# A change to a kernel

A Trainium2 kernel in raw Bass. Each change is traced through the code before it is run; then its result is given, and at the end why.

## The inputs

The reference program's inputs, by name, type and shape:

~~~text
L0_attn_a_x: float32 [1, 2048, 128]
L0_attn_a_w_qkv: float32 [384, 128]
L0_attn_a_w_swiglu: float32 [256, 128]
L0_attn_a_w_out: float32 [128, 128]
L0_attn_b_Wq: float32 [128, 128]
L0_attn_b_bq: float32 [128]
L0_attn_b_Wk: float32 [128, 128]
L0_attn_b_bk: float32 [128]
L0_attn_b_Wv: float32 [128, 128]
L0_attn_b_bv: float32 [128]
L0_attn_b_Wp: float32 [8, 8]
L0_ffn_ln1_w: float32 [2, 128]
L0_ffn_ln1_b: float32 [2, 128]
L0_ffn_ln2_w: float32 [2, 128]
L0_ffn_ln2_b: float32 [2, 128]
L0_ffn_wq: float32 [2, 128, 128]
L0_ffn_wk: float32 [2, 128, 128]
L0_ffn_wv: float32 [2, 128, 128]
L0_ffn_wo: float32 [2, 128, 128]
L0_ffn_bq: float32 [2, 128]
L0_ffn_bk: float32 [2, 128]
L0_ffn_bv: float32 [2, 128]
L0_ffn_bo: float32 [2, 128]
L0_ffn_gate_w: float32 [2, 128, 8]
L0_ffn_gate_b: float32 [2, 8]
L0_ffn_e_w1: float32 [2, 8, 128, 512]
L0_ffn_e_b1: float32 [2, 8, 512]
L0_ffn_e_w2: float32 [2, 8, 512, 128]
L0_ffn_e_b2: float32 [2, 8, 128]
~~~

## The kernel

This version passes the check below. Parts that the changes do not touch are left out, as marked.

~~~python
import numpy as np
import concourse.bass as bass
from concourse import mybir
from contextlib import ExitStack
F32 = mybir.dt.float32
BF16 = mybir.dt.bfloat16
I32 = mybir.dt.int32
ALU = mybir.AluOpType
ACT = mybir.ActivationFunctionType
AXIS_X = mybir.AxisListType.X
P = 128
D = 128
S = 2048
TILES = S // P
CH = 512
CHUNKS = S // CH
TPC = CH // P
HEADS, HD = 16, 8
QUAD = 4
QUADS = HEADS // QUAD
E, FF = 8, 512
FB = FF // P
# ... lines 23 to 28 left out
Q_PARTS = [0, 0, 1, 1, 0, 2]
K_PARTS = [0, 1, 0, 1, 2, 0]
STACK = len(Q_PARTS) * HD
SHIFT_ROW = 64
# ... lines 33 to 35 left out
N_VEC = E_B1 + E * FB
class Steps:
    def __init__(self, engine, sem, base=0):
        self.engine, self.sem, self.base, self.n = engine, sem, base, 0
    def __call__(self, instruction):
        self.n += 1
        instruction.then_inc(self.sem, 1)
        self.engine.wait_ge(self.sem, self.base + self.n)
def token_tiles(i, n=TPC):
    return bass.ds(i * n, n)
class Memory:
    def phase_semaphores(self):
        self.previous, self.current = self.current, []
        def sem(name):
            if name not in self.named:
                self.named[name] = self.ctx.enter_context(self.nc.semaphore(name))
            self.current.append(self.named[name])
            return self.named[name]
# ... lines 54 to 57 left out
    def __init__(self, nc, ctx, ins):
        self.nc, self.ctx, self.named, self.current, self.previous = nc, ctx, {}, [], []
        def sb(name, shape, dt=F32):
            return ctx.enter_context(nc.sbuf_tensor(name, shape, dt))
# ... lines 62 to 64 left out
        self.mean = sb("mean", [P, TILES])
        self.rstd = sb("rstd", [P, TILES])
        self.ident = sb("ident", [P, P])
# ... lines 68 to 70 left out
        self.upto = sb("upto", [P, P])
# ... lines 72 to 78 left out
        self.w_att = sb("w_att", [P, LAYERS, 4, D])
        self.bv = sb("bv_rows", [P, LAYERS + 1, D])
        self.bo = sb("bo_rows", [P, LAYERS, D])
        self.w_b = sb("w_b", [P, 3, D])
        self.mix = sb("mix", [P, P])
        self.gate_w = sb("gate_w", [P, LAYERS, E])
        self.gate_b = sb("gate_b", [P, LAYERS, E])
        self.b2 = sb("b2", [E, LAYERS, D])
        self.w1 = sb("w1", [P, E, FF])
        self.w2 = sb("w2", [P, E, FB, D])
        self.q_stack = sb("q_stack", [P, CHUNKS, QUAD, CH], BF16)
        self.k_scan = sb("k_scan", [P, QUAD, S], BF16)
        self.k_stack = sb("k_stack", [P, QUAD, S], BF16)
        self.v_all = sb("v_all", [P, TILES, D])
        self.v_quad = sb("v_quad", [P, TILES, QUAD, 32])
        self.ids_int = sb("ids_int", [1, TOPK], I32)
        self.expert_weights_in = ctx.enter_context(nc.semaphore("expert_weights_in"))
        self.q_dram = nc.dram_tensor("q_parts", [STACK, HEADS, S], BF16, kind="Internal").ap()
        self.k_dram = nc.dram_tensor("k_parts", [STACK, HEADS, S], BF16, kind="Internal").ap()
        self.o_dram = nc.dram_tensor("attended", [HEADS, 32, S], F32, kind="Internal").ap()
def set_up(nc, m, n):
    ins = m.ins
    with ExitStack() as ctx:
        raw = ctx.enter_context(nc.sbuf_tensor("raw_weights", [P, 6, D], F32))
        rows = ctx.enter_context(nc.sbuf_tensor("vector_rows", [N_VEC, D], F32))
        ps = ctx.enter_context(nc.psum_tensor("setup_ps", [P, 2, 512], F32))
        sem = m.phase_semaphores()
        raw_in, turned, rest_in, built = sem("s_raw_in"), sem("s_turned"), sem("s_rest_in"), sem("s_built")
        mix_zero, v_zero = sem("s_mix_zero"), sem("s_v_zero")
        block = ctx.enter_context(nc.Block())
        def layer_rows(name, at):
            return rows[at:at + LAYERS, :], ins["L0_ffn_" + name]
        @block.sync
        def _(sp):
            loads = [(raw[:, 0:3, :], ins["L0_attn_a_w_qkv"].rearrange("(g p) d -> p g d", p=P)),
                     (raw[:, 3:5, :], ins["L0_attn_a_w_swiglu"].rearrange("(g p) d -> p g d", p=P)),
                     (raw[:, 5, :], ins["L0_attn_a_w_out"]),
                     layer_rows("ln1_w", LN1_W), layer_rows("ln1_b", LN1_B), layer_rows("ln2_w", LN2_W),
                     layer_rows("ln2_b", LN2_B), layer_rows("bq", BQ), layer_rows("bk", BK),
                     (rows[B_BQ:B_BQ + 1, :], ins["L0_attn_b_bq"].rearrange("(a d) -> a d", a=1)),
                     (rows[B_BK:B_BK + 1, :], ins["L0_attn_b_bk"].rearrange("(a d) -> a d", a=1)),
                     (rows[E_B1:N_VEC, :], ins["L0_ffn_e_b1"][0].rearrange("e (i p) -> (e i) p", p=P))]
            for dst, src in loads:
                sp.dma_start(dst, src).then_inc(raw_in, 16)
            rest = [(m.x[:, :, :], ins["L0_attn_a_x"][0].rearrange("(t p) d -> p t d", p=P))]
# ... lines 124 to 134 left out
            for dst, src in rest:
                sp.dma_start(dst, src).then_inc(rest_in, 16)
            sp.wait_ge(mix_zero, 1)
            for h in range(HEADS):
                sp.dma_start(m.mix[HD * h:HD * h + HD, HD * h:HD * h + HD], ins["L0_attn_b_Wp"]).then_inc(rest_in, 16)
# ... lines 140 to 144 left out
            sp.wait_ge(rest_in, 16 * (len(rest) + HEADS))
        @block.gpsimd
        def _(pool):
            m.clear_previous(pool)
            nc.gpsimd.memset(m.ident[:, :], 0.0).then_inc(built, 1)
# ... lines 150 to 152 left out
            nc.gpsimd.memset(m.upto[:, :], 1.0).then_inc(built, 1)
# ... lines 154 to 171 left out
        def _(dve):
            nc.vector.memset(m.mix[:, :], 0.0).then_inc(mix_zero, 1)
            nc.vector.memset(m.q_stack[:, :, :, :].bitcast(F32), 0.0).then_inc(mix_zero, 1)
            for stack in (m.k_scan, m.k_stack):
                nc.vector.memset(stack[:, :, :].bitcast(F32), 0.0).then_inc(mix_zero, 1)
            dve.wait_ge(mix_zero, 4)
            nc.vector.memset(m.k_stack[SHIFT_ROW:SHIFT_ROW + 1, :, :], 1.0)
        @block.tensor
        def _(pe):
            pe.wait_ge(built, 7)
            pe.wait_ge(raw_in, 16 * 12)
            for g in range(6):
                nc.tensor.transpose(ps[:, g // 4, (g % 4) * P:(g % 4 + 1) * P], raw[:, g, :], m.ident[:, :])\
                    .then_inc(turned, 1)
            nc.tensor.transpose(ps[:, 1, 256:256 + N_VEC], rows[:, :], m.ident[0:N_VEC, 0:N_VEC]).then_inc(turned, 1)
        @block.scalar
        def _(act):
            act.wait_ge(turned, 7)
            nc.scalar.activation(m.w_qkv[:, :], ps[:, 0, 0:3 * P], ACT.Copy)
            nc.scalar.activation(m.w_swiglu[:, 0:P], ps[:, 0, 3 * P:4 * P], ACT.Copy)
            nc.scalar.activation(m.w_swiglu[:, P:2 * P], ps[:, 1, 0:P], ACT.Copy)
            nc.scalar.activation(m.w_out[:, :], ps[:, 1, P:2 * P], ACT.Copy)
            nc.scalar.activation(m.vecs[:, :], ps[:, 1, 256:256 + N_VEC], ACT.Copy)
# ... lines 195 to 207 left out
        last = nc.vector.bn_stats(st[:, t, :], src[:, t, :])
# ... lines 209 to 213 left out
        last = nc.vector.tensor_scalar(dst[:, t, :], src[:, t, :], m.mean[:, t:t + 1], m.rstd[:, t:t + 1],
                                       ALU.subtract, ALU.mult)
    step(last)
def stage_a(nc, m, n):
    with ExitStack() as ctx:
        def sb(name, shape, dt=F32):
            return ctx.enter_context(nc.sbuf_tensor(name + n, shape, dt))
        sem = m.phase_semaphores()
# ... lines 222 to 227 left out
        hn = sb("a_hn", [P, TPC, D])
# ... lines 229 to 239 left out
        ps_turn = ctx.enter_context(nc.psum_tensor("a_ps_turn" + n, [P, CH], F32))
        ps_sum = ctx.enter_context(nc.psum_tensor("a_ps_sum" + n, [P, TPC, 2 * D], F32))
        ps_out = ctx.enter_context(nc.psum_tensor("a_ps_out" + n, [P, TPC, D], F32))
        hn_ready, turned, turn_copied = sem("a_hn_ready"), sem("a_turned"), sem("a_turn_copied")
# ... lines 244 to 246 left out
        ug_ready, out_ready, dve_steps = sem("a_ug_ready"), sem("a_out_ready"), sem("a_dve_steps")
        var_ready, rstd_ready = sem("a_var_ready"), sem("a_rstd_ready")
        block = ctx.enter_context(nc.Block())
        uv = ps_qkv[:, 0:2, :].rearrange("p b (t f) -> p (b t) f", t=2)
        @block.vector
        def _(dve):
# ... lines 253 to 264 left out
            with dve.Fori(0, CHUNKS) as i:
# ... lines 266 to 277 left out
                nc.vector.tensor_tensor(tmp8[:, 1, :], tmp8[:, 1, :], tmp8[:, 2, :], ALU.add).then_inc(var_ready, 1)
                dve.wait_ge(rstd_ready, i + 3)
                nc.vector.tensor_scalar(tmp8[:, 5, :], tmp8[:, 4, :], -1.0, None, ALU.mult).then_inc(scales_ready, 1)
# ... lines 281 to 284 left out
                nc.vector.tensor_scalar(eq[:, :, :], eq[:, :, :], 1.0, None, ALU.add).then_inc(sums_in, 1)
# ... lines 286 to 290 left out
                nc.vector.tensor_tensor(y[:, :, :], ps_sum[:, :, D:2 * D], den[:, :, :], ALU.mult).then_inc(y_ready, 1)
# ... lines 292 to 299 left out
                nc.vector.tensor_tensor(ug[:, :, :], eg[:, :, :], uv[:, :, 0:D], ALU.mult).then_inc(ug_ready, 1)
# ... lines 301 to 306 left out
        def _(pool):
            m.clear_previous(pool)
            inverse_root(nc, pool, m, m.rstd[:, :], tmp[:, 0, :], var_ready, rstd_ready, 1)
            inverse_root(nc, pool, m, rh[:, :], tmp[:, 0, :], var_ready, rstd_ready, 2)
            with pool.Fori(0, CHUNKS) as i:
                inverse_root(nc, pool, m, tmp8[:, 4, :], tmp8[:, 1, :], var_ready, rstd_ready, i + 3)
        @block.tensor
        def _(pe):
            with pe.Fori(0, CHUNKS) as i:
                pe.wait_ge(hn_ready, i + 1)
                for r in range(TPC):
                    last = nc.tensor.transpose(ps_turn[:, r * P:(r + 1) * P], hn[:, r, :], m.ident[:, :])
                last.then_inc(turned, 1)
# ... lines 320 to 332 left out
                last.then_inc(turned, 1)
# ... lines 334 to 341 left out
                last.then_inc(turned, 1)
# ... lines 343 to 347 left out
        @block.scalar
        def _(act):
            with act.Fori(0, CHUNKS) as i:
                act.wait_ge(turned, 3 * i + 1)
                nc.scalar.activation(hn_t[:, :], ps_turn[:, :], ACT.Copy).then_inc(turn_copied, 1)
                act.wait_ge(scales_ready, i + 1)
                for r in range(TPC):
                    nc.scalar.activation(wkv[:, r, 0:D], ps_qkv[:, r, D:2 * D], ACT.Exp,
                                         scale=tmp8[:, 4, 2 * r + 1:2 * r + 2])
                    last = nc.scalar.activation(eq[:, r, :], ps_qkv[:, r, 0:D], ACT.Exp,
                                                scale=tmp8[:, 5, 2 * r:2 * r + 1])
                last.then_inc(exps_ready, 1)
                act.wait_ge(turned, 3 * i + 2)
                nc.scalar.activation(y_t[:, :], ps_turn[:, :], ACT.Copy).then_inc(turn_copied, 1)
                act.wait_ge(neg_ready, i + 1)
                nc.scalar.activation(eg[:, :, :], eg[:, :, :], ACT.Exp).then_inc(gate_ready, 1)
                act.wait_ge(turned, 3 * i + 3)
                nc.scalar.activation(g_t[:, :], ps_turn[:, :], ACT.Copy).then_inc(turn_copied, 1)
def project_qkv(nc, m, n, first=None, layer=None):
    mixing = layer is None
    src = m.x if mixing else m.z
    with ExitStack() as ctx:
        def sb(name, shape, dt=F32):
            return ctx.enter_context(nc.sbuf_tensor(name + n, shape, dt))
# ... lines 372 to 404 stand in the diff
            if first:
# ... lines 406 to 537 stand in the diff
    scans = sum(x[0] == "scan" for x in order)
    units = QUAD * sum(blocks)
    before = [QUAD * sum(blocks[:c]) for c in range(CHUNKS)]
    def unit(c, kb, j):
        return before[c] + kb * QUAD + j
    def previous(u, ring):
        return u - ring if u >= ring else u + ring * ((units - 1 - u) // ring) - units
    with ExitStack() as ctx:
        def sb(name, shape, dt=F32):
# ... lines 547 to 557 stand in the diff
                                                                    "h_valued"))
        drained, neg_ready, neg_turned, v_in = (sem(s) for s in ("h_drained_", "h_neg_ready", "h_neg_turned", "h_v_in"))
        q_in = [sem(f"h_q_in{c}") for c in range(CHUNKS)]
        scan_in = [sem(f"h_scan_in{c}") for c in range(CHUNKS)]
        k_in = [sem(f"h_k_in{c}") for c in range(CHUNKS)]
        rows_in = [sem(f"h_rows_in{c}") for c in range(CHUNKS)]
        out_done = [sem(f"h_out_done{c}") for c in range(2)]
        block = ctx.enter_context(nc.Block())
        def cols(c):
            return slice(c * CH, (c + 1) * CH)
        @block.tensor
        def _(pe):
            def scan(q, a, c, j, t, p, width):
                if (j, t, p) == (0, 0, 0):
# ... lines 572 to 588 stand in the diff
                                                m.hide_right[:, :], start=False, stop=True)
                last.then_inc(scanned, 1)
            def scores(q, c, kb, j):
                u = unit(c, kb, j)
                if j == 0 and kb == 0:
                    pe.wait_ge(rows_in[c], 64 * (q + 1))
                if j == 0 and kb % TPC == 0:
                    pe.wait_ge(k_in[kb // TPC], 16 * (q + 1))
                pe.wait_ge(exped, units * (q + 1) + previous(u, RING_S) + 1)
                off = max(0, kb - TPC * c) * P if causal else 0
                diag = causal and kb >= TPC * c
                last = nc.tensor.matmul(ps_scores[:, u % RING_S, off:CH], m.k_stack[:, j, kb * P:(kb + 1) * P],
                                        m.q_stack[:, c, j, off:CH], start=True, stop=not diag)
                if diag:
                    last = nc.tensor.matmul(ps_scores[:, u % RING_S, off:off + P], m.ident_bf[:, :],
                                            m.hide_left[:, :], start=False, stop=True)
                last.then_inc(scored, 1)
            def values(q, c, kb):
                if kb == 0:
                    pe.wait_ge(drained, CHUNKS * q + c)
                if kb % TPC == 0:
                    pe.wait_ge(v_in, CHUNKS * q + kb // TPC + 1)
                pe.wait_ge(exped, units * (q + 1) + unit(c, kb, QUAD - 1) + 1)
                off = max(0, kb - TPC * c) * P if causal else 0
                for j in range(QUAD):
                    nc.tensor.matmul(ps_values[32 * j:32 * j + 32, off:CH], m.v_quad[:, kb, j, :],
                                     probs[:, unit(c, kb, j) % RING_P, off:CH],
                                     start=kb == 0, stop=kb == blocks[c] - 1).then_inc(valued, 1)
# ... lines 617 to 625 left out
            pe.sem_inc(valued, units)
            piece = [0]
            run(0, first, 0)
            with pe.Fori(0, QUADS - 1) as q:
                run(q, order, q * scans + scans_first)
            run(QUADS - 1, order_last, (QUADS - 1) * scans + scans_first)
        @block.scalar
        def _(act):
            act.sem_inc(exped, units)
            def run(q, steps):
                for s in steps:
                    if s[0] == "scores":
                        c, kb, j = s[1:]
                        u = unit(c, kb, j)
                        off = max(0, kb - TPC * c) * P if causal else 0
                        act.wait_ge(scored, units * q + u + 1)
                        act.wait_ge(valued, units * (q + 1) + previous(u, RING_P) + 1)
                        nc.scalar.activation(probs[:, u % RING_P, off:CH], ps_scores[:, u % RING_S, off:CH], ACT.Exp,
                                             scale=SOFTMAX_SCALE).then_inc(exped, 1)
            with act.Fori(0, QUADS - 1) as q:
                run(q, order)
            run(QUADS - 1, order_last)
        @block.vector
        def _(dve):
            nc.vector.memset(negated[:, :], 0.0).then_inc(neg_ready, 1)
            dve.wait_ge(neg_ready, 1)
            def run(q, steps, a, r):
# ... lines 653 to 659 stand in the diff
                                             AXIS_X).then_inc(reduced, 1)
                        a = a + 1
# ... lines 662 to 670 stand in the diff
                                                    ALU.mult).then_inc(neg_ready, 1)
                        dve.wait_ge(neg_ready, r + 2)
                        if c >= 2:
                            dve.wait_ge(rows_in[c - 2], 64 * (own + 1))
                        elif not (isinstance(own, int) and own == 0):
                            dve.wait_ge(rows_in[c + 2], 64 * own)
                        nc.vector.transpose(neg_rows[:, c % 2, :], negated[:, :]).then_inc(neg_turned, 1)
                        dve.wait_ge(neg_turned, r + 1)
                        r = r + 1
                    elif s[0] == "drain":
                        c = s[1]
                        dve.wait_ge(valued, units * (q + 1) + unit(c, blocks[c] - 1, QUAD - 1) + 1)
                        dve.wait_ge(out_done[c % 2], 16 * (2 * q + c // 2))
                        nc.vector.tensor_copy(drained_sb[:, c % 2, :], ps_values[:, :]).then_inc(drained, 1)
            piece = [0]
            ahead = sum(x[0] == "rows" for x in first)
            run(0, first, 0, 0)
            with dve.Fori(0, QUADS - 1) as q:
                run(q, order, q * scans + scans_first, q * CHUNKS + ahead)
            run(QUADS - 1, order_last, (QUADS - 1) * scans + scans_first, (QUADS - 1) * CHUNKS + ahead)
        @block.gpsimd
        def _(pool):
            m.clear_previous(pool)
            def copy_values(q, i):
                nc.gpsimd.tensor_copy(m.v_quad[:, TPC * i:TPC * (i + 1), :, 0:HD],
                                      m.v_all[:, TPC * i:TPC * (i + 1), bass.ds(q * (QUAD * HD), QUAD * HD)]
                                      .rearrange("p k (j d) -> p k j d", d=HD)).then_inc(v_in, 1)
            for i in range(CHUNKS):
                copy_values(0, i)
            with pool.Fori(0, QUADS - 1) as q:
                for i in range(CHUNKS):
                    pool.wait_ge(valued, units * (q + 1) + unit(CHUNKS - 1, TPC * i + TPC - 1, QUAD - 1) + 1)
                    copy_values(q + 1, i)
        @block.sync
        def _(sp):
            def load(dst, dram, q, c, sem_):
                at = dst[0:STACK, c, :, :] if dst is m.q_stack else dst[0:STACK, :, cols(c)]
                sp.dma_start(at, dram[:, bass.ds(q * QUAD, QUAD), cols(c)]).then_inc(sem_, 16)
            def run(q, steps, a, r, reload):
                for s in steps:
                    if s[0] == "scan":
                        a = a + 1
                    elif s[0] == "rows":
                        c = s[1]
                        r = r + 1
                        sp.wait_ge(neg_turned, r)
                        rows = m.q_stack[SHIFT_ROW:SHIFT_ROW + 1, c, :, :]\
# ... lines 718 to 721 left out
                        if reload and c == CHUNKS - 1:
                            sp.wait_ge(scanned, a)
                            for k in range(CHUNKS):
                                load(m.k_scan, m.k_dram, q + 1, k, scan_in[k])
                    elif s[0] == "scores" and reload and s[3] == QUAD - 1:
                        c, kb = s[1:3]
                        if kb == blocks[c] - 1:
                            sp.wait_ge(scored, units * q + unit(c, kb, QUAD - 1) + 1)
                            load(m.q_stack, m.q_dram, q + 1, c, q_in[c])
                        if c == CHUNKS - 1 and kb % TPC == TPC - 1:
                            sp.wait_ge(scored, units * q + unit(c, kb, QUAD - 1) + 1)
                            load(m.k_stack, m.k_dram, q + 1, kb // TPC, k_in[kb // TPC])
                    elif s[0] == "drain":
                        c = s[1]
                        sp.wait_ge(drained, CHUNKS * q + c + 1)
                        sp.dma_start(m.o_dram[bass.ds(q * QUAD, QUAD), :, cols(c)], drained_sb[:, c % 2, :])\
# ... lines 738 to 743 left out
            ahead = sum(x[0] == "rows" for x in first)
# ... lines 745 to 748 left out
            for half in range(2):
                sp.wait_ge(out_done[half], 16 * QUADS * CHUNKS // 2)
def finish_attention(nc, m, n, layer=None):
    dst = m.x if layer is None else m.z
    with ExitStack() as ctx:
        def sb(name, shape, dt=F32):
            return ctx.enter_context(nc.sbuf_tensor(name + n, shape, dt))
        sem = m.phase_semaphores()
# ... lines 757 to 760 left out
        y_ready, projected, dve_steps = sem("f_y_ready"), sem("f_projected"), sem("f_dve_steps")
        block = ctx.enter_context(nc.Block())
        @block.gpsimd
        def _(pool):
            m.clear_previous(pool)
        @block.sync
        def _(sp):
            for c in range(CHUNKS):
                q = slice(c * CH, (c + 1) * CH)
                sp.dma_start(y[:, c, :], m.o_dram[:, 0:HD, q]).then_inc(loaded[c], 16)
                sp.dma_start(sums[:, c, :], m.o_dram[:, HD:HD + 1, q].broadcast_to([HEADS, HD, CH]))\
                    .then_inc(loaded[c], 16)
        @block.vector
        def _(dve):
            step = Steps(dve, dve_steps)
            for c in range(CHUNKS):
                dve.wait_ge(loaded[c], 32)
                step(nc.vector.reciprocal(sums[:, c, :], sums[:, c, :]))
                nc.vector.tensor_tensor(y[:, c, :], y[:, c, :], sums[:, c, :], ALU.mult).then_inc(y_ready, 1)
            for c in range(CHUNKS):
                tiles = dst[:, c * TPC:(c + 1) * TPC, :]
                if layer is not None:
                    step(nc.vector.tensor_tensor(tiles, tiles, m.bo[:, layer:layer + 1, :]
                                                 .broadcast_to([P, TPC, D]), ALU.add))
                dve.wait_ge(projected, c + 1)
                step(nc.vector.tensor_tensor(tiles, tiles, ps[:, c, :, :], ALU.add))
        @block.tensor
        def _(pe):
            right = m.ident[:, :] if layer is None else m.w_att[:, layer, 3, :]
            for c in range(CHUNKS):
                pe.wait_ge(y_ready, c + 1)
                for r in range(TPC):
                    last = nc.tensor.matmul(ps[:, c, r, :], y[:, c, r * P:(r + 1) * P], right, start=True, stop=True)
                last.then_inc(projected, 1)
def top2(nc, step, t, logits, rank):
    full = list(logits.shape)
# ... lines 797 to 822 left out
def experts(nc, m, n, layer, last):
    by_token = layer == 0
    n_exp = E if by_token else TOPK
    with ExitStack() as ctx:
        def sb(name, shape, dt=F32):
            return ctx.enter_context(nc.sbuf_tensor(name + n, shape, dt))
        sem = m.phase_semaphores()
        st = sb("e_st", [P, TILES, 6])
        tmp = sb("e_tmp", [P, 3, TILES])
        hn = sb("e_hn", [P, TPC, D])
        h_t = sb("e_h_t", [P, CH])
# ... lines 834 to 847 left out
        ps_turn = ctx.enter_context(nc.psum_tensor("e_ps_turn" + n, [P, CH], F32))
# ... lines 849 to 851 left out
        hn_ready, turned, h_ready, logits_ready = (sem(s) for s in ("e_hn_ready", "e_turned", "e_h_ready", "e_logits"))
# ... lines 853 to 855 left out
        dve_steps, weights_in, summed, mean_ready = (sem(s) for s in ("e_dve", "e_weights_in", "e_summed", "e_mean"))
        pair_ready, pair_spread = sem("e_pair_ready"), sem("e_pair_spread")
        block = ctx.enter_context(nc.Block())
# ... lines 859 to 861 left out
        full = [P, TPC, E]
        var_ready, rstd_ready = sem("e_var_ready"), sem("e_rstd_ready")
        @block.gpsimd
        def _(pool):
            m.clear_previous(pool)
            inverse_root(nc, pool, m, m.rstd[:, :], tmp[:, 0, :], var_ready, rstd_ready, 1)
        @block.vector
        def _(dve):
            step = Steps(dve, dve_steps)
            token_stats(nc, step, m.z, st, m, tmp, var_ready, rstd_ready, 1)
            def normalise_chunk(i):
                for r in range(TPC):
                    at = bass.ds(i * TPC + r, 1)
                    last_ = nc.vector.tensor_scalar(hn[:, r:r + 1, :], m.z[:, at, :], m.mean[:, at], m.rstd[:, at],
                                                    ALU.subtract, ALU.mult)
                last_.then_inc(hn_ready, 1)
# ... lines 878 to 901 left out
            with dve.Fori(0, CHUNKS) as i:
# ... lines 903 to 918 left out
                for e in range(n_exp):
# ... lines 920 to 922 left out
                    for r in range(TPC):
                        at = bass.ds(i * TPC + r, 1)
# ... lines 925 to 934 left out
        def _(pe):
# ... lines 936 to 994 left out
        def _(act):
# ... lines 996 to 1005 left out
            with act.Fori(0, CHUNKS) as i:
# ... lines 1007 to 1013 left out
                def gelu(e):
                    for b in range(FB):
# ... lines 1016 to 1018 left out
                        bias = m.vecs[:, E_B1 + FB * e + b:E_B1 + FB * e + b + 1] if by_token else b1[:, e, b:b + 1]
# ... lines 1020 to 1026 left out
        if not by_token:
            @block.sync
            def _(sp):
                sp.wait_ge(pair_ready, 1)
                for k in range(TOPK):
                    e = sp.value_load(m.ids_int[0:1, k:k + 1], min_val=0, max_val=E - 1)
                    one = bass.ds(e, 1)
                    sp.dma_start(w1[:, k, :], m.ins["L0_ffn_e_w1"][layer, one].rearrange("e p f -> (e p) f"))\
                        .then_inc(weights_in, 16)
                    sp.dma_start(w2[:, k, :, :], m.ins["L0_ffn_e_w2"][layer, one]
                                 .rearrange("e (i p) d -> p (e i) d", p=P)).then_inc(weights_in, 16)
                    sp.dma_start(b1[:, k, :], m.ins["L0_ffn_e_b1"][layer, one].rearrange("e (i p) -> p (e i)", p=P),
                                 allow_slow_non_contiguous=True)\
                        .then_inc(weights_in, 16)
                sp.wait_ge(weights_in, 16 * 3 * TOPK)
def write_out(nc, m, out):
    with ExitStack() as ctx:
        written = ctx.enter_context(nc.semaphore("written"))
        block = ctx.enter_context(nc.Block())
        @block.sync
        def _(sp):
            sp.dma_start(out[0].rearrange("(t p) d -> p t d", p=P), m.x[:, :, :]).then_inc(written, 16)
            sp.wait_ge(written, 16)
# ... lines 1050 to 1052 left out
        project_qkv(nc, m, tag, first=layer == 0, layer=layer)
        attention_heads(nc, m, tag, causal=True)
        finish_attention(nc, m, tag, layer)
        experts(nc, m, tag, layer, last=layer == LAYERS - 1)
# ... lines 1057 to 1067 left out
def kernel(**inputs):
# ... lines 1069 to 1072 left out
    for name, value in inputs.items():
        a = np.ascontiguousarray(value)
        arrays["in_" + name] = a
        ins[name] = nc.dram_tensor("in_" + name, a.shape, mybir.dt.from_np(a.dtype), kind="ExternalInput").ap()
# ... lines 1077 to 1080 left out
~~~

## The check

Each version is built for the chip and then run in the instruction-level simulator with its race detector on. The run must end, and the outputs must be finite and agree with the reference within bounds. A version can fail by a data race, a semaphore race, a deadlock, NaN or inf, wrong values, a read of memory that it has not written, or a refusal by the build. The simulator fills memory that was never written with NaN and refuses most reads of bytes that still belong to an earlier tile.

## Change 1, to the kernel above

~~~diff
--- before.py
+++ after.py
@@ -372,33 +372,52 @@
         sem = m.phase_semaphores()
         st = sb("p_st", [P, TILES, 6])
         tmp = sb("p_tmp", [P, 3, TILES])
-        hn = sb("p_hn", [P, TPC, D])
-        h_t = sb("p_h_t", [P, CH])
+        hn = sb("p_hn", [P, 2, TPC, D])
+        h_t = sb("p_h_t", [P, 2, CH])
         raw = sb("p_raw", [P, 2, CH])
-        full = sb("p_full", [P, 2, CH])
-        parts = sb("p_parts", [P, 2, 3, CH], BF16)
+        rest = sb("p_rest", [P, 2, CH])
+        parts = sb("p_parts", [P, 2, 2, 3, CH], BF16)
         ps_turn = ctx.enter_context(nc.psum_tensor("p_ps_turn" + n, [P, CH], F32))
-        ps_qk = ctx.enter_context(nc.psum_tensor("p_ps_qk" + n, [P, 2, CH], F32))
+        ps_qk = ctx.enter_context(nc.psum_tensor("p_ps_qk" + n, [P, 2, 2, CH], F32))
         ps_mixed = ctx.enter_context(nc.psum_tensor("p_ps_mixed" + n, [P, 2, CH], F32))
         ps_v = ctx.enter_context(nc.psum_tensor("p_ps_v" + n, [P, TPC, D], F32))
         hn_ready, turned, h_ready = sem("p_hn_ready"), sem("p_turned"), sem("p_h_ready")
         qk_ready, raw_ready, mixed = sem("p_qk_ready"), sem("p_raw_ready"), sem("p_mixed")
-        v_ready, full_ready, high_ready = sem("p_v_ready"), sem("p_full_ready"), sem("p_high_ready")
+        v_ready, high_ready = sem("p_v_ready"), sem("p_high_ready")
         rest_ready, mid_ready, low_ready = sem("p_rest_ready"), sem("p_mid_ready"), sem("p_low_ready")
-        v_kept, written, dve_steps = sem("p_v_kept"), sem("p_written"), sem("p_dve_steps")
+        v_kept, dve_steps = sem("p_v_kept"), sem("p_dve_steps")
+        written = [[sem(f"p_written{k}{slot}") for slot in range(2)] for k in range(2)]
+        var_ready, rstd_ready = sem("p_var_ready"), sem("p_rstd_ready")
         block = ctx.enter_context(nc.Block())
         weights = [m.w_b[:, i, :] if mixing else m.w_att[:, layer, i, :] for i in range(3)]
         bias = [m.vecs[:, c:c + 1] for c in ((B_BQ, B_BK) if mixing else (BQ + layer, BK + layer))]
         bv = m.bv[:, LAYERS if mixing else layer, :]
-        ps_last = ps_mixed if mixing else ps_qk
-        writes = 2 * len(Q_PARTS)
         norms = 2 if first else 1
-        var_ready, rstd_ready = sem("p_var_ready"), sem("p_rstd_ready")
+        def projected(c, k):
+            return ps_mixed[:, k, :] if mixing else ps_qk[:, c % 2, k, :]
+        def write_parts(engine, c, k):
+            dram, parts_of = ((m.q_dram, Q_PARTS), (m.k_dram, K_PARTS))[k]
+            engine.wait_ge(high_ready, 2 * c + k + 1)
+            engine.wait_ge(mid_ready, 2 * c + k + 1)
+            engine.wait_ge(low_ready, 2 * c + k + 1)
+            for g, part in enumerate(parts_of):
+                dst = dram[g * HD:(g + 1) * HD, :, c * CH:(c + 1) * CH].rearrange("d h q -> h d q")
+                engine.dma_start(dst, parts[:, c % 2, k, part, :]).then_inc(written[k][c % 2], 16)
         @block.gpsimd
         def _(pool):
             m.clear_previous(pool)
             for k in range(norms):
                 inverse_root(nc, pool, m, m.rstd[:, :], tmp[:, 0, :], var_ready, rstd_ready, k + 1)
+            for c in range(CHUNKS):
+                write_parts(pool, c, 1)
+            for slot in range(2):
+                pool.wait_ge(written[1][slot], 16 * len(K_PARTS) * CHUNKS // 2)
+        @block.sync
+        def _(sp):
+            for c in range(CHUNKS):
+                write_parts(sp, c, 0)
+            for slot in range(2):
+                sp.wait_ge(written[0][slot], 16 * len(Q_PARTS) * CHUNKS // 2)
         @block.vector
         def _(dve):
             step = Steps(dve, dve_steps)
@@ -406,132 +425,178 @@
                 token_stats(nc, step, m.x, st, m, tmp, var_ready, rstd_ready, 1)
                 normalise(nc, step, m.z, m.x, m)
             token_stats(nc, step, src, st, m, tmp, var_ready, rstd_ready, norms)
-            with dve.Fori(0, CHUNKS) as i:
-                for r in range(TPC):
-                    at = bass.ds(i * TPC + r, 1)
-                    last = nc.vector.tensor_scalar(hn[:, r:r + 1, :], src[:, at, :], m.mean[:, at], m.rstd[:, at],
-                                                   ALU.subtract, ALU.mult)
+            def normalise_chunk(c):
+                if c >= 2:
+                    dve.wait_ge(turned, c - 1)
+                for r in range(TPC):
+                    t = c * TPC + r
+                    last = nc.vector.tensor_scalar(hn[:, c % 2, r, :], src[:, t, :], m.mean[:, t:t + 1],
+                                                   m.rstd[:, t:t + 1], ALU.subtract, ALU.mult)
                 last.then_inc(hn_ready, 1)
+            normalise_chunk(0)
+            normalise_chunk(1)
+            for c in range(CHUNKS):
                 if mixing:
-                    dve.wait_ge(qk_ready, 2 * i + 2)
                     for k in range(2):
-                        nc.vector.tensor_scalar(raw[:, k, :], ps_qk[:, k, :], bias[k], None, ALU.add)\
+                        dve.wait_ge(qk_ready, 2 * c + k + 1)
+                        nc.vector.tensor_scalar(raw[:, k, :], ps_qk[:, c % 2, k, :], bias[k], None, ALU.add)\
                             .then_inc(raw_ready, 1)
-                    dve.wait_ge(mixed, 2 * i + 2)
-                else:
-                    dve.wait_ge(qk_ready, 2 * i + 2)
+                dve.wait_ge(v_ready, c + 1)
+                nc.vector.tensor_tensor(m.v_all[:, c * TPC:(c + 1) * TPC, :], ps_v[:, :, :],
+                                        bv.unsqueeze(1).broadcast_to([P, TPC, D]), ALU.add).then_inc(v_kept, 1)
+                if c + 2 < CHUNKS:
+                    normalise_chunk(c + 2)
                 for k in range(2):
+                    dve.wait_ge(high_ready, 2 * c + k + 1)
+                    if c:
+                        dve.wait_ge(low_ready, 2 * (c - 1) + k + 1)
                     if mixing:
-                        nc.vector.tensor_copy(full[:, k, :], ps_last[:, k, :]).then_inc(full_ready, 1)
+                        nc.vector.tensor_tensor(rest[:, k, :], projected(c, k), parts[:, c % 2, k, 0, :],
+                                                ALU.subtract).then_inc(rest_ready, 1)
                     else:
-                        nc.vector.tensor_scalar(full[:, k, :], ps_last[:, k, :], bias[k], None, ALU.add)\
-                            .then_inc(full_ready, 1)
-                dve.wait_ge(v_ready, i + 1)
-                nc.vector.tensor_tensor(m.v_all[:, token_tiles(i), :], ps_v[:, :, :],
-                                        bv.unsqueeze(1).broadcast_to([P, TPC, D]), ALU.add).then_inc(v_kept, 1)
+                        nc.vector.scalar_tensor_tensor(rest[:, k, :], projected(c, k), bias[k],
+                                                       parts[:, c % 2, k, 0, :], ALU.add, ALU.subtract)\
+                            .then_inc(rest_ready, 1)
                 for k in range(2):
-                    dve.wait_ge(high_ready, 2 * i + k + 1)
-                    nc.vector.tensor_tensor(full[:, k, :], full[:, k, :], parts[:, k, 0, :], ALU.subtract)\
-                        .then_inc(rest_ready, 1)
-                for k in range(2):
-                    dve.wait_ge(mid_ready, 2 * i + k + 1)
-                    nc.vector.tensor_tensor(parts[:, k, 2, :], full[:, k, :], parts[:, k, 1, :], ALU.subtract)\
-                        .then_inc(low_ready, 1)
+                    dve.wait_ge(mid_ready, 2 * c + k + 1)
+                    nc.vector.tensor_tensor(parts[:, c % 2, k, 2, :], rest[:, k, :], parts[:, c % 2, k, 1, :],
+                                            ALU.subtract).then_inc(low_ready, 1)
         @block.tensor
         def _(pe):
-            with pe.Fori(0, CHUNKS) as i:
-                pe.wait_ge(hn_ready, i + 1)
-                for r in range(TPC):
-                    last = nc.tensor.transpose(ps_turn[:, r * P:(r + 1) * P], hn[:, r, :], m.ident[:, :])
+            def transpose_chunk(c):
+                pe.wait_ge(hn_ready, c + 1)
+                if c:
+                    pe.wait_ge(h_ready, c)
+                for r in range(TPC):
+                    last = nc.tensor.transpose(ps_turn[:, r * P:(r + 1) * P], hn[:, c % 2, r, :], m.ident[:, :])
                 last.then_inc(turned, 1)
-                pe.wait_ge(h_ready, i + 1)
-                pe.wait_ge(full_ready, 2 * i)
+            transpose_chunk(0)
+            transpose_chunk(1)
+            for c in range(CHUNKS):
+                pe.wait_ge(h_ready, c + 1)
+                if c >= 2:
+                    pe.wait_ge(raw_ready if mixing else rest_ready, 2 * (c - 1))
                 for k in range(2):
-                    nc.tensor.matmul(ps_qk[:, k, :], weights[k], h_t[:, :], start=True, stop=True)\
+                    nc.tensor.matmul(ps_qk[:, c % 2, k, :], weights[k], h_t[:, c % 2, :], start=True, stop=True)\
                         .then_inc(qk_ready, 1)
-                pe.wait_ge(v_kept, i)
-                for r in range(TPC):
-                    last = nc.tensor.matmul(ps_v[:, r, :], h_t[:, r * P:(r + 1) * P], weights[2],
+                if c:
+                    pe.wait_ge(v_kept, c)
+                for r in range(TPC):
+                    last = nc.tensor.matmul(ps_v[:, r, :], h_t[:, c % 2, r * P:(r + 1) * P], weights[2],
                                             start=True, stop=True)
                 last.then_inc(v_ready, 1)
                 if mixing:
                     for k in range(2):
-                        pe.wait_ge(raw_ready, 2 * i + k + 1)
+                        pe.wait_ge(raw_ready, 2 * c + k + 1)
+                        if c:
+                            pe.wait_ge(rest_ready, 2 * (c - 1) + k + 1)
                         nc.tensor.matmul(ps_mixed[:, k, :], m.mix[:, :], raw[:, k, :], start=True, stop=True)\
                             .then_inc(mixed, 1)
+                if c + 2 < CHUNKS:
+                    transpose_chunk(c + 2)
         @block.scalar
         def _(act):
-            with act.Fori(0, CHUNKS) as i:
-                act.wait_ge(turned, i + 1)
+            def copy_chunk(c):
+                act.wait_ge(turned, c + 1)
+                if c >= 2:
+                    act.wait_ge(v_ready, c - 1)
                 if mixing:
-                    nc.scalar.activation(h_t[:, :], ps_turn[:, :], ACT.Copy).then_inc(h_ready, 1)
+                    nc.scalar.activation(h_t[:, c % 2, :], ps_turn[:, :], ACT.Copy).then_inc(h_ready, 1)
                 else:
-                    nc.scalar.activation(h_t[:, :], ps_turn[:, :], ACT.Identity,
+                    nc.scalar.activation(h_t[:, c % 2, :], ps_turn[:, :], ACT.Identity,
                                          scale=m.vecs[:, LN1_W + layer:LN1_W + layer + 1],
                                          bias=m.vecs[:, LN1_B + layer:LN1_B + layer + 1]).then_inc(h_ready, 1)
-                act.wait_ge(written, 16 * writes * i)
+            copy_chunk(0)
+            copy_chunk(1)
+            for c in range(CHUNKS):
                 for k in range(2):
-                    act.wait_ge(full_ready, 2 * i + k + 1)
-                    nc.scalar.activation(parts[:, k, 0, :], full[:, k, :], ACT.Copy).then_inc(high_ready, 1)
+                    act.wait_ge(mixed if mixing else qk_ready, 2 * c + k + 1)
+                    if c >= 2:
+                        act.wait_ge(written[k][c % 2], 16 * len(Q_PARTS) * (c // 2))
+                    if mixing:
+                        nc.scalar.activation(parts[:, c % 2, k, 0, :], projected(c, k), ACT.Copy)\
+                            .then_inc(high_ready, 1)
+                    else:
+                        nc.scalar.activation(parts[:, c % 2, k, 0, :], projected(c, k), ACT.Identity, bias=bias[k])\
+                            .then_inc(high_ready, 1)
+                if c + 2 < CHUNKS:
+                    copy_chunk(c + 2)
                 for k in range(2):
-                    act.wait_ge(rest_ready, 2 * i + k + 1)
-                    nc.scalar.activation(parts[:, k, 1, :], full[:, k, :], ACT.Copy).then_inc(mid_ready, 1)
-        @block.sync
-        def _(sp):
-            with sp.Fori(0, CHUNKS) as i:
-                for k, (dram, order) in enumerate(((m.q_dram, Q_PARTS), (m.k_dram, K_PARTS))):
-                    sp.wait_ge(high_ready, 2 * i + k + 1)
-                    sp.wait_ge(mid_ready, 2 * i + k + 1)
-                    sp.wait_ge(low_ready, 2 * i + k + 1)
-                    for g, part in enumerate(order):
-                        dst = dram[g * HD:(g + 1) * HD, :, bass.ds(i * CH, CH)].rearrange("d h q -> h d q")
-                        sp.dma_start(dst, parts[:, k, part, :]).then_inc(written, 16)
-            sp.wait_ge(written, 16 * writes * CHUNKS)
+                    act.wait_ge(rest_ready, 2 * c + k + 1)
+                    nc.scalar.activation(parts[:, c % 2, k, 1, :], rest[:, k, :], ACT.Copy).then_inc(mid_ready, 1)
+SCAN_KEYS = 512
+RING_A = 4
+RING_S, RING_P = 3, 8
+MARGIN = 1500
+FASTEST = 110
+LEAD_CAUSAL, LEAD_FULL = 64, 64
 def attention_schedule(causal, last_quad):
-    ahead = 2 if causal else 1
+    lead = LEAD_CAUSAL if causal else LEAD_FULL
     blocks = [TPC * (c + 1) if causal else TILES for c in range(CHUNKS)]
-    def pieces(c, nxt):
-        out = []
+    pieces = []
+    for c in range(CHUNKS):
         for j in range(QUAD):
             for t in range(TPC):
                 keys = (TPC * c + t + 1) * P if causal else S
-                for p in range(-(-keys // 1024)):
-                    out.append(("scan", c, j, t, p, min(1024, keys - 1024 * p), nxt))
-        return out + [("rows", c, nxt)]
-    chunk_of = {0: [2], 1: [], 2: [3], 3: []} if causal else {0: [1], 1: [2], 2: [3], 3: []}
-    order, pending = [], None
-    work = []
-    for s in range(CHUNKS):
-        ahead_work = [x for c in chunk_of[s] for x in pieces(c, False)]
-        if s == CHUNKS - 1 and not last_quad:
-            ahead_work = [x for c in range(ahead) for x in pieces(c, True)]
-        units = [(s, kb, j) for kb in range(blocks[s]) for j in range(QUAD)]
-        if causal and s == 0:
-            held, units0 = ahead_work, units
-            continue
-        if causal and s == 1:
-            ahead_work, units = held, units0 + units
-        work.append((units, ahead_work))
-    for units, ahead_work in work:
-        spread = max(1, len(units) - 6)
-        given = 0
-        for u, (c, kb, j) in enumerate(units):
-            order.append(("scores", c, kb, j))
-            upto = min(len(ahead_work), -(-len(ahead_work) * (u + 1) // spread))
-            order += ahead_work[given:upto]
-            given = upto
-            if j == QUAD - 1:
-                if pending:
-                    order.append(("values", *pending))
-                    if pending[1] == blocks[pending[0]] - 1:
-                        order.append(("drain", pending[0]))
-                pending = (c, kb)
-        order += ahead_work[given:]
+                for p in range(-(-keys // SCAN_KEYS)):
+                    pieces.append((c, j, t, p, min(SCAN_KEYS, keys - SCAN_KEYS * p)))
+    units = [(c, kb, j) for c in range(CHUNKS) for kb in range(blocks[c]) for j in range(QUAD)]
+    def unit_cost(c, kb):
+        return (CH - (max(0, kb - TPC * c) * P if causal else 0)) + 40
+    starts, total = [], 0
+    for c, kb, j in units:
+        starts.append(total)
+        total += unit_cost(c, kb)
+    begins = [starts[units.index((c, 0, 0))] for c in range(CHUNKS)] + [total]
+    own, following = pieces[lead:], ([] if last_quad else pieces[:lead])
+    work = [(x, False) for x in own] + [(x, True) for x in following]
+    costs = [x[4] + 60 for x, _ in work]
+    pace = total / sum(x[4] + 60 for x in pieces)
+    even, at = [], 0.0
+    for cost in costs:
+        even.append(at)
+        at += cost * pace
+    latest, bound = [0.0] * len(work), float(total)
+    for i in range(len(work) - 1, -1, -1):
+        (c, *_), nxt = work[i]
+        if not nxt:
+            bound = min(bound, begins[c] - MARGIN)
+        bound -= costs[i] * FASTEST / 100
+        latest[i] = bound
+    times = []
+    for i, ((c, *_), nxt) in enumerate(work):
+        when = min(even[i], latest[i])
+        if nxt:
+            when = max(when, begins[c + 1] + 600, begins[CHUNKS - 1] + 1200)
+        times.append(max(when, times[-1] if times else when))
+    order, pending, given = [], None, 0
+    def give(upto_time):
+        nonlocal given
+        while given < len(work) and times[given] <= upto_time:
+            (c, j, t, p, width), nxt = work[given]
+            order.append(("scan", c, j, t, p, width, nxt))
+            given += 1
+            if given == len(work) or work[given][0][0] != c:
+                if (c, j, t) == (c, QUAD - 1, TPC - 1):
+                    order.append(("rows", c, nxt))
+    for u, (c, kb, j) in enumerate(units):
+        order.append(("scores", c, kb, j))
+        give(starts[u])
+        if j == QUAD - 1:
+            if pending:
+                order.append(("values", *pending))
+                if pending[1] == blocks[pending[0]] - 1:
+                    order.append(("drain", pending[0]))
+            pending = (c, kb)
+    give(float("inf"))
     order += [("values", *pending), ("drain", pending[0])]
-    first = [x for c in range(ahead) for x in pieces(c, False)]
+    first = []
+    for i, (c, j, t, p, width) in enumerate(pieces[:lead]):
+        first.append(("scan", c, j, t, p, width, False))
+        if pieces[i + 1][0] != c:
+            first.append(("rows", c, False))
     return first, order, blocks
 def attention_heads(nc, m, n, causal):
-    RING_S, RING_P = 3, 8
     first, order, blocks = attention_schedule(causal, False)
     _, order_last, _ = attention_schedule(causal, True)
     scans_first = sum(x[0] == "scan" for x in first)
@@ -547,11 +612,11 @@
             return ctx.enter_context(nc.sbuf_tensor(name + n, shape, dt))
         sem = m.phase_semaphores()
         probs = sb("h_probs", [P, RING_P, CH])
-        maxima = sb("h_maxima", [P, 2, QUAD * TPC, 2])
+        maxima = sb("h_maxima", [P, 2, QUAD * TPC, S // SCAN_KEYS])
         negated = sb("h_negated", [P, 32], BF16)
         neg_rows = sb("h_neg_rows", [P, 2, 32], BF16)
         drained_sb = sb("h_drained", [P, 2, CH])
-        ps_scan = ctx.enter_context(nc.psum_tensor("h_ps_scan" + n, [P, 2, 1024], F32))
+        ps_scan = ctx.enter_context(nc.psum_tensor("h_ps_scan" + n, [P, RING_A, SCAN_KEYS], F32))
         ps_scores = ctx.enter_context(nc.psum_tensor("h_ps_scores" + n, [P, RING_S, CH], F32))
         ps_values = ctx.enter_context(nc.psum_tensor("h_ps_values" + n, [P, CH], F32))
         scanned, reduced, scored, exped, valued = (sem(s) for s in ("h_scanned", "h_reduced", "h_scored", "h_exped",
@@ -572,17 +637,17 @@
                     pe.wait_ge(q_in[c], 16 * (q + 1))
                     for k in ([c] if causal or c else range(CHUNKS)):
                         pe.wait_ge(scan_in[k], 16 * (q + 1))
-                if not (isinstance(a, int) and a < 2):
-                    pe.wait_ge(reduced, a - 1)
-                slot = piece[0] % 2
+                if not (isinstance(a, int) and a < RING_A):
+                    pe.wait_ge(reduced, a - RING_A + 1)
+                slot = piece[0] % RING_A
                 piece[0] += 1
                 at = (TPC * c + t) * P
                 queries = m.q_stack[:, c, j, t * P:(t + 1) * P]
                 for o in range(0, width, CH):
                     w = min(CH, width - o)
-                    diag = causal and 1024 * p + o + w == at + P
+                    diag = causal and SCAN_KEYS * p + o + w == at + P
                     last = nc.tensor.matmul(ps_scan[:, slot, o:o + w], queries,
-                                            m.k_scan[:, j, 1024 * p + o:1024 * p + o + w],
+                                            m.k_scan[:, j, SCAN_KEYS * p + o:SCAN_KEYS * p + o + w],
                                             start=True, stop=not diag)
                     if diag:
                         last = nc.tensor.matmul(ps_scan[:, slot, o + w - P:o + w], m.ident_bf[:, :],
@@ -653,7 +718,7 @@
                 for s in steps:
                     if s[0] == "scan":
                         c, j, t, p, width = s[1:6]
-                        slot = piece[0] % 2
+                        slot = piece[0] % RING_A
                         piece[0] += 1
                         dve.wait_ge(scanned, a + 1)
                         nc.vector.reduce_max(maxima[:, c % 2, TPC * j + t, p:p + 1], ps_scan[:, slot, 0:width],
@@ -662,9 +727,9 @@
                     elif s[0] == "rows":
                         c, own = s[1], (q + 1 if s[2] else q)
                         dve.wait_ge(reduced, a)
-                        two = not causal or (c + 1) * CH > 1024
-                        if two:
-                            nc.vector.tensor_reduce(negated[:, 0:QUAD * TPC], maxima[:, c % 2, :, :], AXIS_X, ALU.max,
+                        n_pieces = -(-(S if not causal else (c + 1) * CH) // SCAN_KEYS)
+                        if n_pieces > 1:
+                            nc.vector.tensor_reduce(negated[:, 0:QUAD * TPC], maxima[:, c % 2, :, 0:n_pieces], AXIS_X, ALU.max,
                                                     negate=True).then_inc(neg_ready, 1)
                         else:
                             nc.vector.tensor_scalar(negated[:, 0:QUAD * TPC], maxima[:, c % 2, :, 0], -1.0, None,
~~~

### Trace

1. Hunks in order.
- Projection buffers: `hn` [P,2,4,128], `h_t` [P,2,512], `full` renamed `rest`, `parts` [P,2,2,3,512] BF16, `ps_qk` [P,2,2,512].
- Projection semaphores: `full_ready` goes and `written` becomes four. `write_parts` stores q from sync and k from gpsimd.
- Vector, tensor, scalar in the projection: `Fori` becomes a Python loop with chunks prepared two ahead.
- `attention_schedule`: pieces of 512 keys, a lead of 64 pieces, order set by times.
- Attention: `maxima` [P,2,16,4], `ps_scan` [P,4,512], `reduced` wait at distance `RING_A`, `n_pieces` in place of `two`.

2. Space. Projection PSUM is `ps_turn` 1 bank, `ps_qk` 4, `ps_mixed` 2, `ps_v` 1, so 8 of 8. Attention is 4 + 3 + 1 = 8. SBUF grows by 2 KiB (`hn`), 2 KiB (`h_t`) and 6 KiB (`parts`). The large printed persistent tensors come to roughly 110 to 130 KiB and the projection's own to under 30 KiB, well below the usable 208 KiB.

3. Transposes. T0 waits `hn_ready` 1. T1 waits `hn_ready` 2 and `h_ready` 1, so `ps_turn` has been copied. T2 waits `h_ready` 2. `normalise_chunk(2)` reuses `hn` slot 0 after `turned` 1, and chunk 3 reuses slot 1 after `turned` 2. `copy_chunk(2)` overwrites `h_t` slot 0 after `v_ready` 1. The chunk 0 q/k matmuls precede that v group, and matmuls complete in program order.

4. Does the look-ahead deadlock? At c=0 PE issues q/k, v, and (mixing) mixed, then T2. T2 needs `hn_ready` 3, which DVE gives after `v_ready` 1 and before it waits on `high_ready`. ACT gives the highs, then `copy_chunk(2)` needs `turned` 3, then the mids. DVE's rest needs only highs, and low waits for mids. At c=1 the mixing matmul wants `rest_ready` 1 and 2, which DVE gives at c=0 without PE's c=1 work. At c=3 no preparation remains. The waits form no cycle.

5. PSUM reuse without mixing. At c=2, `pe.wait_ge(rest_ready, 2 * (c - 1))` is 2, so both slot 0 banks have been read by DVE. DVE read them after `high_ready`, so ACT is finished too. ACT on k=1 and DVE on k=0 use different banks.

6. PSUM reuse with mixing. `raw_ready` 2 frees slot 0 of `ps_qk`. `ps_mixed` bank k waits for `rest_ready` 2(c-1)+k+1. `raw[:, k]` has one slot. Can DVE overwrite it at c=1 while the mixed matmul of c=0 reads it? DVE has already waited for `high_ready` k+1, and ACT raised that after `mixed` k+1.

7. `rest` at chunk c waits `low_ready` 2(c-1)+k+1, and low follows `mid_ready`, so both readers are done. Low reading `rest` from the same engine is covered by `mid_ready`, which follows `rest_ready`.

8. `parts`. At c=2 ACT waits `written[k][0]` for 16·6·1 = 96, all six stores of chunk 0. At c=3 slot 1 also needs 96. Chunk 2's stores cannot start before chunk 2's high, so they cannot fill that count. DVE's low write into the slot comes after high and mid of the same chunk, hence after the stores. The final waits are 16·6·4//2 = 192, exactly two chunks per slot. The gpsimd queue only stores k, without cast or transpose, so SWDGE is legal. Its rows are 1 KiB runs, 128 per DMA.

9. Operands. `scalar_tensor_tensor` takes one PSUM tensor, a [P,1] pointer and one SBUF BF16 tensor; only one tensor input is in PSUM. It computes (x + bias) − high, while ACT Identity rounds x + bias to BF16, so the split still sums back to the value. With mixing the bias enters in `raw`, as before.

10. Causal pieces. Chunk c has keys (4c+t+1)·128, so c+1 pieces for every t: 16, 32, 48, 64, total 160. The lead is chunks 0 and 1 plus 16 pieces of chunk 2, ending at j=1, t=1, p=0. `first` gets rows 0 and 1, since `pieces[64]` is still chunk 2. The own part is 32 + 64 = 96 and the following part 64. Rows emitted are 2, 3, then next 0 and 1. The partial chunk fails `(c, j, t) == (c, QUAD - 1, TPC - 1)`, so no early rows. Four rows per trip match `q * CHUNKS + ahead`.

11. Full attention: 64 pieces per chunk, the lead is chunk 0, `first` has rows 0, and `order` has rows 1, 2, 3 and next 0. The trip has 256 scans.

12. Slot continuity over `Fori`: `piece[0]` is 64 at entry and each trip adds 160 or 256, all multiples of 4, so slots repeat. Scan a waits `reduced` ≥ a−3, which covers scan a−4, the previous user. For a=4 that is 1. Each slot is one bank.

13. Can PE reach scores of c before the rows of c? Causal unit costs give begins 0, 5760, 20352, 43776, total 76032. Own chunk 2 pieces have time at most 20352−1500, and chunk 3 at most 42276. The largest unit is 552, so `give` emits them before `begins[c]`. Negative times merely place chunk 2 scans behind the first scores unit. Full: begins are multiples of 35328 and chunk 1 is bounded by 33828. Both lists are monotone, so `max(..., times[-1])` does not push own pieces later.

14. Next-quad scans. Times are at least `begins[3] + 1200`, after rows 3 and after all scores of chunks 0 to 2. SP loads `k_scan` after `scanned` a at rows 3, and `q_stack[c]` after the last scores of c. Each chunk's scan at (0,0,0) waits `q_in[c]` and `scan_in`. Chunk 2's carried part uses the new q and k, and its remainder uses the same contents next trip, since `k_scan` is reloaded only at rows 3. The caller line choosing q for scans is left out.

15. Maxima slot c%2: next chunk 0 follows rows 2, and next chunk 2 follows next rows 0, in DVE order. `n_pieces` = c+1 causal, 4 full, so `0:n_pieces` reads only written columns; chunk 0 causal takes column 0. Does `diag` mark one piece? 512p + w equals at + P only on the last, and w ≥ 128.

16. `neg_rows`: rows 2 waits `rows_in[0]` 64(q+1), and next rows 0 waits `rows_in[2]` 64(q+1), both issued earlier in SP's list. Drains still alternate two slots. Values for chunk c follow scores of the next block, with 8 probs slots: scores 4kb+7 needs exp 4kb+4, which needs values of unit 4kb−4, already issued. SP's initial loads are left out; all chunks were scanned before too.

17. No step found a failing access. The riskiest new one is reuse of `parts` slots under stores from two queues, closed by `act.wait_ge(written[k][c % 2], 16 * len(Q_PARTS) * (c // 2))`. Next is the chunk 2 lead crossing the loop edge, closed by counts divisible by 4. The forecast is a pass, with residual risk in the left-out SP lines.

Verdict before the run: it passes the check (chance of passing: 87 in 100).

### Result

The version failed with a semaphore race.

~~~text
SemaphoreRace: Pool (I-7818) drains, which waits for semaphore $139 p_written10 to reach 384, the software DGE's count for the DMAs it queued on it, but the semaphore is at 192 after being decremented or cleared without a dma_reset: on hardware Pool is still waiting (dma_reset the semaphore before clearing it).
~~~

## Trying a fix

The message says that Pool drains while the software DGE expects 384 on `p_written10`, which stands at 192 after a decrement or clear without a dma_reset. `written[1][0]` has that name. One `project_qkv` queues `len(K_PARTS)` = 6 stores of 16 for each of two even chunks, so 192. The named semaphores are reused by a later call, after `clear_previous`, whose body is left out but which likely clears them. The semaphore restarts and reaches 192 again, while the DGE count goes on to 384. The change set this off with `write_parts(pool, c, 1)`; `p_written11` has the same slip. The k stores need either a reset of the DGE count at the clear or a queue outside the software DGE. The sync queue is printed, issued every part store before the change, and already carries q with a reused semaphore. No other printed line issues a DMA from Pool.

~~~diff
--- before.py
+++ after.py
@@ -409,14 +409,12 @@
             for k in range(norms):
                 inverse_root(nc, pool, m, m.rstd[:, :], tmp[:, 0, :], var_ready, rstd_ready, k + 1)
-            for c in range(CHUNKS):
-                write_parts(pool, c, 1)
-            for slot in range(2):
-                pool.wait_ge(written[1][slot], 16 * len(K_PARTS) * CHUNKS // 2)
         @block.sync
         def _(sp):
             for c in range(CHUNKS):
-                write_parts(sp, c, 0)
-            for slot in range(2):
-                sp.wait_ge(written[0][slot], 16 * len(Q_PARTS) * CHUNKS // 2)
+                for k in range(2):
+                    write_parts(sp, c, k)
+            for k in range(2):
+                for slot in range(2):
+                    sp.wait_ge(written[k][slot], 16 * len(Q_PARTS) * CHUNKS // 2)
         @block.vector
         def _(dve):
~~~

With no store queued by Pool, the software DGE keeps no count for `p_written10` or `p_written11`. Both lists have six parts, so each of the four semaphores still ends at 192, and ACT's wait for 96 still covers one chunk. SP now serves q then k of each chunk; neither waits for work of a later chunk, so no cycle arises. Space is unchanged. The remaining risk is a fault in the later attention phases that this one hid. Chance of passing: 85 in 100.

The patched version passed the check.

The run bears out that the k stores' queue was the fault; the patched version was not run on a chip. The patch cures it, since Pool queues no part stores. It gives up the second issuing queue, so k stores are issued after the chunk's q stores. "need either a reset of the DGE count at the clear or a queue outside the software DGE" is too narrow: a separate semaphore for each call, which no phase clears, would also serve. The body of `clear_previous` is left out, so that it is the place of the clear was inferred; the message itself reports only a decrement or a clear without a dma_reset.

## Why change 1 failed

The deciding rule comes from the message: the software DGE's count for a semaphore survives a clear without `dma_reset`, so a cleared semaphore does not start afresh for DMAs that Pool queues. Before the change every part store was a `sp.dma_start`, which that count never included. The message says that Pool would still be waiting on hardware. The Trainium skill's DMA page asks for a dedicated semaphore that is 0 at first DMA use. No chip run is shown, so harm on a chip is likely, not settled.

The trace in hindsight. Step 8 went wrong. It counted "The final waits are 16·6·4//2 = 192" for one call and judged the move to gpsimd by "without cast or transpose, so SWDGE is legal". The 192 is correct, but one call was taken to stand for all, whichever engine issues the DMA. No step visited `m.clear_previous(pool)` or the reuse through `self.named`.

The printed code showed `if name not in self.named`, the append to `self.current`, and a call of `project_qkv` with `layer=layer` and `tag`. Those lines call for a look at the second use to anyone who knows the software DGE rule.

Step 17 named the right buffers as riskiest, but for slot reuse within one call. The recounted figures of steps 10, 11 and 13, among them 160 and 256 scans and the begins up to 43776, hold.

To carry over. Wherever Pool queues a DMA, newly or by a move from another queue, check whether its completion semaphore is decremented or cleared without `dma_reset` and then used again, and carry the software DGE's count into the second use.
